# A change to a kernel

A Trainium2 kernel in raw Bass. Each change is traced through the code before it is run; then its result is given, and at the end why.

## The inputs

From the reference program:

~~~python
kernel_name = 'mk_recurrent_d1_jaxref_r4_831326'
_drawn_inputs = setup_inputs
def setup_inputs(seed: int=0):
    np.random.seed(seed)
    _w = jnp.asarray
    def _L0_attn_setup():
        import jax, jax.numpy as jnp
        import numpy as np
        from math import sqrt
        EMBED_DIM = 256
        NUM_HEADS = 16
        HEAD_DIM = EMBED_DIM // NUM_HEADS
        CAUSAL = True
        key = jax.random.key(seed)
        ks = jax.random.split(key, 5)
        B, S, E = (2, 512, EMBED_DIM)
        x = jax.random.normal(ks[0], (B, S, E), dtype=jnp.float32)
        scale = 1.0 / sqrt(E)
        Wq = jax.random.normal(ks[1], (E, E), dtype=jnp.float32) * scale
        Wk = jax.random.normal(ks[2], (E, E), dtype=jnp.float32) * scale
        Wv = jax.random.normal(ks[3], (E, E), dtype=jnp.float32) * scale
        Wo = jax.random.normal(ks[4], (E, E), dtype=jnp.float32) * scale
        return {'x': x, 'Wq': Wq, 'Wk': Wk, 'Wv': Wv, 'Wo': Wo}
    _L0_attn_in = _L0_attn_setup()
    def _L0_ffn_setup():
        import jax, jax.numpy as jnp
        import numpy as np
        DIM = 256
        HIDDEN = 768
        SCALE = 1.0 / 127.0
        def _dequant(w_int, dtype):
            return w_int.astype(dtype) * jnp.asarray(SCALE, dtype)
        key = jax.random.key(seed)
        k_x, k_g, k_u, k_d = jax.random.split(key, 4)
        x = jax.random.normal(k_x, (4, 512, DIM), dtype=jnp.float32)
        w_gate = jax.random.randint(k_g, (HIDDEN, DIM), -127, 128, dtype=jnp.int32)
        w_up = jax.random.randint(k_u, (HIDDEN, DIM), -127, 128, dtype=jnp.int32)
        w_down = jax.random.randint(k_d, (DIM, HIDDEN), -127, 128, dtype=jnp.int32)
        return {'x': x, 'w_gate': w_gate, 'w_up': w_up, 'w_down': w_down}
    _L0_ffn_in = _L0_ffn_setup()
    _d = {'L0_attn_x': _L0_attn_in['x'], 'L0_attn_Wq': _L0_attn_in['Wq'], 'L0_attn_Wk': _L0_attn_in['Wk'], 'L0_attn_Wv': _L0_attn_in['Wv'], 'L0_attn_Wo': _L0_attn_in['Wo'], 'L0_ffn_w_gate': _L0_ffn_in['w_gate'], 'L0_ffn_w_up': _L0_ffn_in['w_up'], 'L0_ffn_w_down': _L0_ffn_in['w_down']}
    _x0 = _d['L0_attn_x']
    _d['L0_attn_x'] = jax.random.normal(jax.random.fold_in(jax.random.key(seed), 1), (16, 512, 256), dtype=_x0.dtype)
    del _x0
    return _d
def setup_inputs(seed=0):
    import zlib
    import numpy as np
    out = dict(_drawn_inputs(seed))
    spreads = {}
    factors = {}
    for name, (base, spread) in spreads.items():
        noise = np.random.default_rng([zlib.crc32(name.encode()), seed]).standard_normal(out[name].shape)
        drawn = base * np.exp(spread * noise) if base else spread * noise
        out[name] = jnp.asarray(drawn.astype(out[name].dtype))
    for name, factor in factors.items():
        out[name] = (out[name] * factor).astype(out[name].dtype)
    return out
~~~

## The kernel

This version passes the check below. Parts that the changes do not touch are left out, as marked.

~~~python
import concourse.bass as bass
from concourse import mybir
from contextlib import ExitStack
FP32, F32R, BF16, INT32 = mybir.dt.float32, mybir.dt.float32r, mybir.dt.bfloat16, mybir.dt.int32
ACT = mybir.ActivationFunctionType
ALU = mybir.AluOpType
AX = mybir.AxisListType
P = 128
B, S, E = 16, 512, 256
LOOPS = (B - 3) // 2
H = 16
D = E // H
F = 768
KT = E // P
FT = F // P
TT = S // P
PAIRS = H // 2
HALF = 2 * P
STACK = 64
MROW = STACK - 2
VW = D + 1
SCALE_W = 1.0 / 127.0
SCALE_S = 1.0 / D ** 0.5
EPS = 1e-5
MASKED = -3.0e38
COUNT = dict(
    f_tr=1, f_qk=4, f_v=2, f_gu=FT, f_dn=2, f_op=2, f_mt=2, f_sm=22, f_st=20, f_pv=12,
    d_ln=3, d_rs=1, d_rc=2, d_xn=1, d_xh=1, d_xl=1, d_qh=4, d_ql=4, d_v=2, d_t=FT, d_a=FT, d_h=FT,
    d_hh=FT, d_hl=FT, d_t2=2, d_g=2, d_y=2, d_fin=2, d_nmh=2, d_nml=2, d_sm=22, d_ex=20,
    d_mk=20, d_ov=4, d_on=2, d_oh=2, d_ol=2)
MAXIMA = [(i, range(j, j + together)) for first in (0, PAIRS // 2) for i, together in ((0, 4), (1, 2), (2, 1), (3, 1))
          for j in range(first, first + PAIRS // 2, together)]
PIECES = [[(0, 0, 0)], [(1, 0, 0)], [(0, 1, 0), (0, 3, 384)], [(1, 1, 0), (1, 3, 384)], [(0, 2, 0), (1, 2, 256)]]
RELEASED = dict(tr="d_xl", qk="d_ql", v="d_v", gu="d_h", dn="d_g", op="d_y", mt="d_nml", sm="d_sm", st="d_ex")
WIDTH = dict(tr=2, qk=1, v=1, gu=2, dn=1, op=1, mt=1, sm=2, st=2)
FILL = dict(tr=.5, qk=1.4, v=1.4, gu=1.9, dn=2.8, op=1.4, mt=.1, sm=.2, st=.3, pv=.9, mk=.2)
HELD = dict(tr=2.5, qk=1.2, v=.8, gu=3., dn=1.5, op=1., mt=1., sm=1.6, st=1.3)
RING = 7
def one(kind, ahead, *ks):
    return [(kind, ahead, k) for k in ks]
def beats():
    maxima = {0: one("sm", 0, 17), 1: one("sm", 0, 18), 2: one("sm", 0, 19, 20), 3: one("sm", 0, 21), 4: [],
              5: one("sm", 1, 0), 6: one("sm", 1, 1, 2), 7: one("sm", 1, 3, 4), 8: one("sm", 1, 5), 9: one("sm", 1, 6),
              10: one("sm", 1, 7, 8), 11: one("sm", 1, 9, 10), 12: one("sm", 1, 11), 13: one("sm", 1, 12),
              14: one("sm", 1, 13, 14), 15: one("sm", 1, 15, 16)}
    halved = {0: one("ga", 0, 5), 1: one("hs", 0, 5), 6: one("ga", 1, 0) + one("hs", 1, 0), 8: one("ga", 1, 1) + one("hs", 1, 1),
              10: one("ga", 1, 2) + one("hs", 1, 2), 13: one("ga", 1, 3) + one("hs", 1, 3), 14: one("ga", 1, 4) + one("hs", 1, 4)}
    fill = {0: one("tr", 1, 0) + one("qk", 1, 0) + one("ld", 2, 0) + one("xr", -1, 0),
            1: one("qk", 1, 1) + one("ls", 1, 0) + one("od", -1, 1),
            2: one("ls", 1, 1) + one("or", -1, 1) + one("qk", 1, 2),
            3: one("ls", 1, 2) + one("ob", -1, 1) + one("dn", 0, 1),
            4: one("mt", 0, 1) + one("qk", 1, 3) + one("on", -1, 1),
            5: one("os", -1, 1) + one("ls", 1, 3) + one("gu", 1, 0),
            6: one("op", -1, 0),
            7: one("gu", 1, 1),
            8: one("od", 0, 0) + one("op", -1, 1) + one("v", 1, 0) + one("la", 2, 0),
            9: one("or", 0, 0) + one("gu", 1, 2),
            10: one("ob", 0, 0) + one("v", 1, 1),
            11: one("on", 0, 0) + one("dn", 1, 0),
            12: one("os", 0, 0) + one("mt", 1, 0) + one("gu", 1, 3),
            13: one("lb", 2, 0) + one("gu", 1, 4),
            14: [],
            15: one("gu", 1, 5)}
    units = []
    for n in range(16):
        g, r = divmod(n, 4)
        units += one("st", 0, *[5 * g + u for u in ((0, 1), (2, 3), (4,), ())[r]]) + maxima[n]
        units += one("pv", 0, 3 * g + r - 1) if r else []
        units += [u for u in halved.get(n, []) if u[0] == "ga"]
        units += [("mk", ahead, k) for _, ahead, k in maxima[n]]
        units += [u for u in halved.get(n, []) if u[0] == "hs"] + fill[n]
    return units
def banked(units):
    free, out = [0.] * RING, []
    for now in range(3):
        free, out, held, now = [max(0., t - 100.) for t in free], [], {}, 0.
        for kind, ahead, k in units:
            if kind in WIDTH:
                w = WIDTH[kind]
                spots = range(0, RING - 1, 2) if w == 2 else (6, 4, 5, 2, 3, 0, 1)
                at = min(spots, key=lambda n: max([now] + free[n:n + w]))
                held[kind, k] = banks = tuple(range(at, at + w))
                now = max([now] + free[at:at + w]) + FILL[kind]
                free[at:at + w] = [now + HELD[kind]] * w
            else:
                banks = held.get((dict(mk="sm", ga="gu").get(kind), k), ())
                now += FILL.get(kind, 0.)
            out.append((kind, ahead, k, banks))
        free = [t - now + 100. for t in free]
    return [(kind, ahead, k, banks or held.get((dict(ga="gu").get(kind), k), ())) for kind, ahead, k, banks in out]
PERIOD = banked(beats())
def schedule(last=True, current=True, following=True, after_next=True):
    kept = {-1: last, 0: current, 1: following, 2: after_next}
    return [u for u in PERIOD if kept[u[1]]]
def build(nc, x, wqT, wkT, wvT, woT, wgT, wuT, wdT, out, scratch_o, scratch_r):
    with ExitStack() as ctx:
        def sb(name, shape, dt=FP32):
            return ctx.enter_context(nc.sbuf_tensor(name, shape, dt))
        def sem(name):
            return ctx.enter_context(nc.semaphore(name))
        W = {w: [sb(f"w{w}_{part}", [P, k, n]) for part in ("hi", "lo")]
             for w, k, n in (("k", KT, E), ("q", KT, E), ("v", KT, E), ("g", KT, F), ("u", KT, F), ("d", FT, E), ("o", KT, E))}
        XR = sb("x_again", [P, TT, E])
        XIN = sb("x_in", [P, TT, E])
        XN = sb("xn", [P, TT, E])
        STATS = sb("stats", [P, TT, 6])
        MV = sb("mv", [P, TT, 2])
        VAR = sb("var", [P, TT])
        RSTD = sb("rstd", [P, TT])
        MINUS_HALF = sb("minus_half", [P, TT])
        XT = [sb(f"xt_{part}", [P, KT, S]) for part in ("hi", "lo")]
        QKP = [sb(f"qk_{part}", [P, 2, S]) for part in ("hi", "lo")]
        QS = [sb(f"q_stack{i}", [P, PAIRS, S]) for i in range(2)]
        KS = [sb(f"k_stack{i}", [P, PAIRS, S]) for i in range(2)]
        V = [sb(f"v{i}", [P, TT, H, VW]) for i in range(2)]
        MX = sb("row_max", [P, 2, P])
        NM = [sb(f"neg_max_{part}", [64, P]) for part in ("hi", "lo")]
        PR = sb("probs", [P, 4, 2, 512])
        O = sb("o", [P, 2, S])
        OC = sb("o_compact", [P, S])
        SUMS = sb("sums", [64, 64])
        RSUMS = sb("sum_reciprocals", [64, 64])
        RDEN = sb("o_reciprocals", [P, S])
        OT = [sb(f"o_{part}", [P, KT, S]) for part in ("hi", "lo")]
        T = sb("tanh", [P, 2, 2 * HALF])
        HF = sb("h", [P, 2, 2 * HALF])
        HT = [sb(f"h_{part}", [P, FT, HALF]) for part in ("hi", "lo")]
        T2 = sb("tanh_out", [P, 2 * E])
        GATES = sb("gates", [P, 2, TT, E])
        G = [GATES[:, i, :, :] for i in range(2)]
        Y = sb("y", [P, 2 * E])
        LOW = sb("low_parts", [P, 4])
        LOW1 = sb("low_parts_all", [1, 1])
        FLAG = sb("low_parts_used", [1, 1], INT32)
        IDF = sb("identity", [P, P])
        IDB = sb("identity_bf16", [P, P], BF16)
        MASK = sb("causal_mask", [P, 4, P], BF16)
        ZERO = sb("zeros", [P, 512], BF16)
        PS = ctx.enter_context(nc.psum_tensor("bank", [P, RING, 512], FP32))
        PVB = ctx.enter_context(nc.psum_tensor("values", [P, 512], FP32))
# ... lines 141 to 143 left out
        s_w = {w: sem(f"s_w{w}") for w in W}
        c_wf, c_wh, c_wl = sem("c_wf"), sem("c_wh"), sem("c_wl")
        s_xr, s_sum, s_rst = sem("s_xr"), sem("s_sum"), sem("s_rst")
        s_x, s_out = sem("s_x"), sem("s_out")
        s_m = [sem(f"s_m{i}") for i in range(2)]
        s_stack = [sem(f"s_stack{i}") for i in range(4)]
        s_ost = [sem(f"s_ost{i}") for i in range(2)]
        s_oc = [sem(f"s_oc{i}") for i in range(2)]
        def r(ap):
            return ap.bitcast(F32R)
        def both(banks):
            return PS[:, banks[0]:banks[0] + 2, :]
        def nth(name, beta, k):
            return beta * COUNT[name] + k + 1
        def wait(e, s, value, apart=False):
            if isinstance(value, int) and value <= 0:
                return
            e.wait_ge(s, value)
            if (apart or e is nc.sync) and not isinstance(value, int):
                e.sem_inc(s_passed, 1)
        def after(e, name, beta, k, apart=False):
            wait(e, sems[name], nth(name, beta, k), apart)
        def signal(ins, name):
            ins.then_inc(sems[name], 1)
# ... lines 168 to 172 left out
        def weights_split(e, beta, w):
            if isinstance(beta, int) and beta == 0:
                wait(e, c_wl, ORDER.index(w) + 1)
        short = [False]
        def u_ld(en, e, beta, par, k, banks, prev):
            if en == "sp":
                after(e, "d_xn", beta - 1, 0)
                e.dma_start(XIN[:], x[beta].rearrange("(t p) e -> p t e", p=P)).then_inc(s_x, 16)
        def u_xr(en, e, beta, par, k, banks, prev):
            if en == "sp":
                wait(e, s_out, 32 * beta)
                e.dma_start(XR[:], x[beta].rearrange("(t p) e -> p t e", p=P)).then_inc(s_xr, 16)
        def u_la(en, e, beta, par, k, banks, prev):
            if en == "dve":
                wait(e, s_x, 16 * (beta + 1))
                for t in range(TT):
                    last = e.bn_stats(STATS[:, t, :], XIN[:, t, :])
# ... lines 190 to 199 left out
        def u_lb(en, e, beta, par, k, banks, prev):
            if en == "dve":
                after(e, "d_rs", beta, 0)
                after(e, "f_tr", beta - 1, 0)
                for t in range(TT):
                    last = e.tensor_scalar(XN[:, t, :], XIN[:, t, :], MV[:, t, 0:1], RSTD[:, t:t + 1],
                                           ALU.subtract, ALU.mult)
                signal(last, "d_xn")
        def u_tr(en, e, beta, par, k, banks, prev):
            if en == "pe":
                after(e, "d_xn", beta, 0)
                prev(e)
                for kt in range(KT):
                    for t in range(TT):
                        last = e.transpose(PS[:, banks[kt], t * P:(t + 1) * P], XN[:, t, kt * P:(kt + 1) * P], IDF[:])
                signal(last, "f_tr")
            elif en == "act":
                after(e, "f_tr", beta, 0)
                signal(e.activation(r(XT[0][:]), both(banks), ACT.Copy), "d_xh")
            elif en == "dve":
                after(e, "d_xh", beta, 0)
                signal(e.tensor_tensor(r(XT[1][:]), both(banks), XT[0][:], ALU.subtract), "d_xl")
        def u_qk(en, e, beta, par, k, banks, prev):
            w, m, slot = "kqkq"[k], k // 2, k % 2
            if en == "pe":
                after(e, "d_xl", beta, 0)
                weights_split(e, beta, w)
                prev(e)
                for t in range(KT):
                    last = parts_product(PS[:, banks[0], :], [part[:, t, m * P:(m + 1) * P] for part in W[w]],
                                         [part[:, t, :] for part in XT], t == 0, t == KT - 1)
                signal(last, "f_qk")
            elif en == "act":
                after(e, "f_qk", beta, k)
                wait(e, s_stack[(k + 2) % 4], 96 * (beta + m))
                signal(e.activation(r(QKP[0][:, slot, :]), PS[:, banks[0], :], ACT.Copy), "d_qh")
            elif en == "dve":
                after(e, "d_qh", beta, k)
                signal(e.tensor_tensor(r(QKP[1][:, slot, :]), PS[:, banks[0], :], QKP[0][:, slot, :], ALU.subtract), "d_ql")
        def u_ls(en, e, beta, par, k, banks, prev):
            if en == "sp":
                m, slot = k // 2, k % 2
                after(e, "d_ql", beta, k)
                half = slice(m * PAIRS // 2, (m + 1) * PAIRS // 2)
                stack, order = ((KS[par], (0, 0, 1)), (QS[par], (0, 1, 0)))[slot]
                for n, part in enumerate(order):
                    for parity in range(2):
                        at = 64 * parity + D * n
                        e.dma_start(stack[at:at + D, half, :], QKP[part][64 * parity:64 * parity + 64, slot, :])\
                         .then_inc(s_stack[k], 16)
        def u_v(en, e, beta, par, k, banks, prev):
            if en == "pe":
                weights_split(e, beta, "v")
                prev(e)
                for j in range(2):
                    t = 2 * k + j
                    for kt in range(KT):
                        last = parts_product(PS[:, banks[0], j * E:(j + 1) * E], [part[:, kt, t * P:(t + 1) * P] for part in XT],
                                             [part[:, kt, :] for part in W["v"]], kt == 0, kt == KT - 1)
                signal(last, "f_v")
            elif en == "act":
                after(e, "f_v", beta, k)
                signal(e.activation(V[par][:, 2 * k:2 * k + 2, :, 0:D].rearrange("p t h d -> p (t h) d"),
                                    PS[:, banks[0], :].rearrange("p (h d) -> p h d", d=D), ACT.Copy), "d_v")
        def u_gu(en, e, beta, par, k, banks, prev):
            half, pair = divmod(k, FT // 2)
            if en == "pe":
# ... lines 267 to 273 left out
                                                 [part[:, kt, f * P:(f + 1) * P] for part in W[w]],
                                                 [part[:, kt, half * HALF:(half + 1) * HALF] for part in XT],
                                                 kt == 0, kt == KT - 1, ((0, 0), (0, 1), (1, 0))[:2 if short[0] else 3])
                signal(last, "f_gu")
            elif en == "act":
                after(e, "f_gu", beta, k)
                after(e, "d_h", beta, k - 2)
                signal(e.activation(T[:, k % 2, :], PS[:, banks[0], :], ACT.Tanh, scale=0.5 * SCALE_W), "d_t")
        def u_ga(en, e, beta, par, k, banks, prev):
            slot = k % 2
            if en == "dve":
                after(e, "d_t", beta, k)
                signal(e.scalar_tensor_tensor(out=T[:, slot, :], in0=T[:, slot, :], scalar=1.0, in1=PS[:, banks[0], :],
                                              op0=ALU.add, op1=ALU.mult), "d_a")
                after(e, "d_a", beta, k)
                after(e, "d_hl", beta, k - 2)
                signal(e.scalar_tensor_tensor(out=HF[:, slot, :], in0=PS[:, banks[1], :], scalar=0.5 * SCALE_W * SCALE_W,
                                              in1=T[:, slot, :], op0=ALU.mult, op1=ALU.mult), "d_h")
        def u_hs(en, e, beta, par, k, banks, prev):
            f, slot = 2 * (k % (FT // 2)), k % 2
            if en == "act":
# ... lines 295 to 299 left out
                after(e, "d_hh", beta, k)
                signal(e.tensor_tensor(r(HT[1][:, f:f + 2, :]).rearrange("p f s -> p (f s)"), HF[:, slot, :],
                                       HT[0][:, f:f + 2, :].rearrange("p f s -> p (f s)"), ALU.subtract), "d_hl")
        def u_dn(en, e, beta, par, k, banks, prev):
            if en == "pe":
                after(e, "d_hl", beta, FT // 2 * (k + 1) - 1)
                weights_split(e, beta, "d")
                prev(e)
                for j in range(2):
                    for f in range(FT):
                        last = parts_product(PS[:, banks[0], j * E:(j + 1) * E], [part[:, f, j * P:(j + 1) * P] for part in HT],
                                             [part[:, f, :] for part in W["d"]], f == 0, f == FT - 1,
                                             ((0, 0), (1, 0), (0, 1))[:2 if short[0] else 3])
                signal(last, "f_dn")
            elif en == "act":
                after(e, "f_dn", beta, k)
                after(e, "d_g", beta, k - 1)
                signal(e.activation(T2[:], PS[:, banks[0], :], ACT.Tanh, scale=0.5 * SCALE_W), "d_t2")
            elif en == "dve":
                after(e, "d_t2", beta, k)
                signal(e.scalar_tensor_tensor(out=G[par][:, 2 * k:2 * k + 2, :].rearrange("p t e -> p (t e)"), in0=T2[:],
                                              scalar=1.0, in1=PS[:, banks[0], :], op0=ALU.add, op1=ALU.mult), "d_g")
        def u_sm(en, e, beta, par, k, banks, prev):
            i, pairs = MAXIMA[k]
            keys, half = P * (i + 1), k // (len(MAXIMA) // 2)
            if en == "pe":
                if k % (len(MAXIMA) // 2) == 0:
                    for which in range(2):
                        wait(e, s_stack[2 * half + which], 96 * (beta + 1))
                prev(e)
                for j, pair in enumerate(pairs):
                    for parity, n in enumerate(banks):
                        low = 64 * parity
                        nc.tensor.matmul(PS[:, n, j * keys:(j + 1) * keys],
                                         r(QS[par][low:low + MROW, pair, i * P:(i + 1) * P]),
                                         r(KS[par][low:low + MROW, pair, 0:keys]), start=j == 0, stop=False,
                                         skip_group_check=True)
        def u_mk(en, e, beta, par, k, banks, prev):
            i, pairs = MAXIMA[k]
            keys, n, half = P * (i + 1), len(pairs), k // (len(MAXIMA) // 2)
            if en == "pe":
                for m in banks:
                    scores = PS[:, m, 0:n * keys].rearrange("p (n t) -> p n t", n=n)
                    last = nc.tensor.matmul(scores[:, :, i * P:keys], IDB[:], MASK[:, 0:n, :], start=False, stop=True,
                                            skip_group_check=True)
                signal(last, "f_sm")
            elif en == "dve":
                after(e, "f_sm", beta, k)
                at = pairs[0] % (PAIRS // 2)
                rows = MX[:, half, 32 * half:32 * half + 32].rearrange("p (b n i) -> p b n i", b=2, i=TT)[:, :, at:at + n, i]
                scores = PS[:, banks[0]:banks[0] + 2, 0:n * keys].rearrange("p b (n t) -> p b n t", n=n)
                signal(e.tensor_reduce(rows, scores, axis=AX.X, op=ALU.max), "d_sm")
        def u_mt(en, e, beta, par, k, banks, prev):
# ... lines 353 to 355 left out
                signal(e.transpose(PS[:, banks[0], 0:P], MX[:, k, :], IDF[:]), "f_mt")
            elif en == "act":
                after(e, "f_mt", beta, k)
                wait(e, s_m[k], 64 * beta)
                signal(e.activation(r(NM[0][half, :]), PS[half, banks[0], 0:P], ACT.Copy, scale=-1.0), "d_nmh")
            elif en == "dve":
                after(e, "d_nmh", beta, k)
                signal(e.scalar_tensor_tensor(out=r(NM[1][half, :]), in0=PS[half, banks[0], 0:P], scalar=-1.0, in1=NM[0][half, :],
                                              op0=ALU.mult, op1=ALU.subtract), "d_nml")
            elif en == "sp":
                after(e, "d_nml", beta, k)
                for parity in range(2):
                    for part in range(2):
                        row = 64 * parity + MROW + part
                        e.dma_start(QS[par][row:row + 1, 4 * k:4 * k + 4, :].rearrange("o a (i s) -> o (a i) s", i=TT),
                                    NM[part][32 * k + 16 * parity:32 * k + 16 * parity + 16, :]).then_inc(s_m[k], 16)
        def u_st(en, e, beta, par, k, banks, prev):
            g, kind = divmod(k, len(PIECES))
            if en == "pe":
                if k % 10 == 0:
                    wait(e, s_m[k // 10], 64 * (beta + 1))
                prev(e)
                for cp, j, at in PIECES[kind]:
                    for parity, n in enumerate(banks):
                        low, pair, w = 64 * parity, 2 * g + cp, S - j * P
                        last = nc.tensor.matmul(PS[:, n, at:at + w], r(KS[par][low:low + STACK, pair, j * P:(j + 1) * P]),
                                                r(QS[par][low:low + STACK, pair, j * P:S]), start=True, stop=True)
                signal(last, "f_st")
            elif en == "act":
                before, kind_before = divmod(k - 4, len(PIECES))
                after(e, "f_pv", beta, 3 * before + kind_before // 2)
                after(e, "f_st", beta, k)
                signal(e.activation(PR[:, k % 4, :, :], both(banks), ACT.Exp, scale=SCALE_S), "d_ex")
            elif en == "pool":
                after(e, "d_ex", beta, k, apart=True)
                for starts in (((0, 2, 512),), ((0, 2, 512),), ((0, 2, 512), (384, 2, 512)),
                               ((0, 2, 512), (384, 2, 512)), ((0, 4, 256),))[kind]:
                    at, many, apart = starts
                    diag = PR[:, k % 4, :, :].rearrange("p b s -> p (b s)").rearrange("p (m s) -> p m s", s=apart)[:, :, at:at + P]
                    last = e.affine_select(out=diag, in_=diag, compare_op=ALU.is_ge, fill=0.0, base=0,
                                           pattern=[[0, many], [1, P]], channel_multiplier=-1)
                signal(last, "d_mk")
# ... lines 398 to 422 left out
        def heads8(k):
            return scratch_o[k * 2 * P:(k + 1) * 2 * P, :].rearrange("(h r) s -> h r s", r=32)
# ... lines 425 to 438 left out
        def u_ob(en, e, beta, par, k, banks, prev):
            if en == "sp":
                wait(e, s_rst, 32 * beta + 16 * (k + 1))
                e.dma_start(RDEN[:], scratch_r[k].rearrange("h (o s) -> h o s", o=1).to_broadcast([8, D, S])).then_inc(s_oc[k], 16)
        def u_on(en, e, beta, par, k, banks, prev):
            if en == "pool":
                wait(e, s_oc[k], 32 * (beta + 1))
                signal(e.tensor_tensor(OC[:], OC[:], RDEN[:], ALU.mult), "d_on")
        def u_os(en, e, beta, par, k, banks, prev):
            if en == "act":
                after(e, "d_on", beta, k)
# ... lines 450 to 453 left out
        def u_op(en, e, beta, par, k, banks, prev):
# ... lines 455 to 462 left out
                signal(last, "f_op")
            elif en == "dve":
                after(e, "f_op", beta, k)
                after(e, "d_fin", beta, k - 1)
                signal(e.scalar_tensor_tensor(out=Y[:], in0=PS[:, banks[0], :], scalar=0.5 * SCALE_W,
                                              in1=G[par][:, 2 * k:2 * k + 2, :].rearrange("p t e -> p (t e)"),
                                              op0=ALU.mult, op1=ALU.mult), "d_y")
            elif en == "pool":
                after(e, "d_y", beta, k)
                if k == 0:
                    wait(e, s_xr, 16 * (beta + 1))
                rows = XR[:, 2 * k:2 * k + 2, :].rearrange("p t e -> p (t e)")
                signal(e.tensor_tensor(rows, Y[:], rows, ALU.add), "d_fin")
            elif en == "sp":
                after(e, "d_fin", beta, k)
                e.dma_start(out[beta].rearrange("(t p) e -> p t e", p=P)[:, 2 * k:2 * k + 2, :],
                            XR[:, 2 * k:2 * k + 2, :]).then_inc(s_out, 16)
        def u_wt(en, e, beta, par, k, banks, prev):
            w, src, stage, free = WEIGHTS[k]
            if en == "sp":
                wait(e, c_wl, free)
                dst = stage if src.dtype == FP32 else stage.bitcast(INT32)
                e.dma_start(dst.rearrange("p (t n) -> p t n", t=src.shape[0] // P),
                            src.rearrange("(t p) n -> p t n", p=P)).then_inc(s_w[w], 16)
            elif en == "act":
                if src.dtype == FP32:
                    e.wait_ge(s_w[w], 16)
                else:
                    e.wait_ge(c_wf, "gud".index(w) + 1)
                e.activation(r(W[w][0][:]).rearrange("p t n -> p (t n)"), stage, ACT.Copy).then_inc(c_wh, 1)
            elif en == "dve":
                e.wait_ge(s_w[w], 16)
# ... lines 495 to 497 left out
                e.tensor_tensor(r(W[w][1][:]).rearrange("p t n -> p (t n)"), stage,
                                W[w][0][:].rearrange("p t n -> p (t n)"), ALU.subtract).then_inc(c_wl, 1)
        def u_fl(en, e, beta, par, k, banks, prev):
            if en == "dve" and k == 0:
                e.wait_ge(c_wl, len(W))
# ... lines 503 to 507 left out
            elif en == "dve":
                e.wait_ge(s_flag, 5)
                e.tensor_reduce(LOW1[:], PVB[0:1, 0:P], axis=AX.X, op=ALU.max).then_inc(s_flag, 1)
                e.wait_ge(s_flag, 6)
                e.tensor_scalar(FLAG[:], LOW1[:], 0.0, None, ALU.is_gt).then_inc(s_flag, 1)
            elif en == "pe" and k == 1:
                e.wait_ge(s_flag, 4)
                e.transpose(PVB[0:1, 0:P], LOW[:, 3:4], IDF[:]).then_inc(s_flag, 1)
        UNIT = dict(wt=u_wt, ld=u_ld, xr=u_xr, la=u_la, lb=u_lb, tr=u_tr, qk=u_qk, ls=u_ls, v=u_v, gu=u_gu, ga=u_ga, hs=u_hs,
                    fl=u_fl, dn=u_dn, sm=u_sm, mk=u_mk, mt=u_mt, st=u_st, pv=u_pv, od=u_od, ob=u_ob, on=u_on, os=u_os, op=u_op)
        UNIT["or"] = u_or
        def step(en, e, b, parity, units, users):
            for kind, ahead, k, banks in units:
                def prev(e, *also, banks=banks, ahead=ahead):
                    latest = {u[0]: u for u in sorted([users[n] for n in banks if n in users] + [(kind, ahead, k) for kind, k in also])}
                    for last, last_ahead, last_k in latest.values():
                        after(e, RELEASED[last], b + last_ahead, last_k)
                UNIT[kind](en, e, b + ahead, (parity + ahead) % 2, k, banks, prev)
                if kind in RELEASED:
                    users.update((n, (kind, ahead, k)) for n in banks)
            return {n: (kind, ahead - 1, k) for n, (kind, ahead, k) in users.items()}
        stage_p = PR[:].rearrange("p a b c -> p (a b c)")
        stage_g = GATES[:].rearrange("p a t e -> p (a t e)")
        WEIGHTS = [
# ... lines 532 to 534 left out
        ORDER = [w for w, *_ in WEIGHTS]
        def first_step(en, e):
            for kind in ("ld", "la", "lb"):
                UNIT[kind](en, e, 0, 0, 0, (), None)
            if en == "pool":
                for v in V:
                    e.memset(v[:], 1.0).then_inc(s_const, 1)
                for i in range(2):
                    e.memset(KS[i][:], 1.0).then_inc(s_const, 1)
                    e.memset(QS[i][:], 0.0).then_inc(s_const, 1)
                e.memset(MX[:], 0.0).then_inc(s_const, 1)
            for k in ((0, 1, 2, 3, 4, 5) if en == "sp" else (0, 1)):
                u_wt(en, e, 0, 0, k, (), None)
            if en == "sp":
                e.wait_ge(s_const, 14)
            units = schedule(last=False, current=False)
            at = {(kind, k): i for i, (kind, _, k, _) in enumerate(units)}
            before = {at["mk", 0]: ("wt", ()), at["gu", 0]: ("wt", (2, 3)), at["v", 0]: ("wt", (4, 5)), at["dn", 0]: ("wt", (6,)), at["mt", 0]: ("fl", (0,))}
            users, start = {}, 0
            for i in sorted(before):
                users = step(en, e, -1, 1, units[start:i], users)
                users = {n: (kind, ahead + 1, k) for n, (kind, ahead, k) in users.items()}
# ... lines 557 to 580 left out
        def run(en, e):
            users = first_step(en, e)
            if en == "sp":
                e.wait_ge(s_const, 15)
            if en in ("act", "sp"):
                wait(e, c_wl, len(W))
            if en != "pe":
                later_steps(en, e, users)
                return
            e.wait_ge(s_const, 15)
            e.wait_ge(s_flag, 7)
            large = e.value_load(FLAG[0:1, 0:1], min_val=0, max_val=1)
            with e.If(large):
                short[0] = False
                later_steps(en, e, dict(users))
            with e.Else():
                short[0] = True
                later_steps(en, e, dict(users))
        block = ctx.enter_context(nc.Block())
        @block.gpsimd
        def _(e):
            e.memset(IDF[:], 0.0).then_inc(s_const, 1)
            e.memset(IDB[:], 0.0).then_inc(s_const, 1)
            e.memset(MASK[:], 0.0).then_inc(s_const, 1)
            e.memset(ZERO[:], 0.0).then_inc(s_const, 1)
            e.memset(MINUS_HALF[:], -0.5).then_inc(s_const, 1)
            e.wait_ge(s_const, 5)
            for m in (IDF, IDB):
                e.affine_select(out=m[:], in_=m[:], compare_op=ALU.not_equal, fill=1.0, base=0,
                                pattern=[[-1, P]], channel_multiplier=1).then_inc(s_const, 1)
            e.affine_select(out=MASK[:], in_=MASK[:], compare_op=ALU.is_ge, fill=MASKED, base=0,
                            pattern=[[0, 4], [-1, P]], channel_multiplier=1).then_inc(s_const, 1)
            run("pool", e)
        @block.sync
        def _(e):
            run("sp", e)
            e.wait_ge(s_out, 32 * B)
        @block.scalar
        def _(e):
            run("act", e)
        @block.vector
        def _(e):
            run("dve", e)
        @block.tensor
        def _(e):
            e.wait_ge(s_const, 8)
            nc.tensor.matmul(PVB[:], ZERO[:, 0:P], ZERO[:], start=True, stop=True).then_inc(s_fixed, 1)
            run("pe", e)
_IN = [("x", "L0_attn_x"), ("wqT", "L0_attn_Wq"), ("wkT", "L0_attn_Wk"), ("wvT", "L0_attn_Wv"), ("woT", "L0_attn_Wo"),
       ("wgT", "L0_ffn_w_gate"), ("wuT", "L0_ffn_w_up"), ("wdT", "L0_ffn_w_down")]
def kernel(**inputs):
# ... lines 632 to 636 left out
    for name, source in _IN:
# ... lines 638 to 643 left out
        args.append(nc.dram_tensor(name, a.shape, mybir.dt.from_np(a.dtype), kind="ExternalInput").ap())
    out = nc.dram_tensor("out", [B, S, E], FP32, kind="ExternalOutput").ap()
    scratch_o = nc.dram_tensor("scratch_o", [H * 32, S], FP32).ap()
    scratch_r = nc.dram_tensor("scratch_r", [KT, 8, S], FP32).ap()
# ... lines 648 to 651 left out
~~~

## The check

Each version is built for the chip and then run in the instruction-level simulator with its race detector on. The run must end, and the outputs must be finite and agree with the reference within bounds. A version can fail by a data race, a semaphore race, a deadlock, NaN or inf, wrong values, a read of memory that it has not written, or a refusal by the build. The simulator fills memory that was never written with NaN and refuses most reads of bytes that still belong to an earlier tile.

## Change 1, to the kernel above

~~~diff
--- before.py
+++ after.py
@@ -17,14 +17,14 @@
 PAIRS = H // 2
 HALF = 2 * P
 STACK = 64
-MROW = STACK - 2
+MROW = 3
 VW = D + 1
 SCALE_W = 1.0 / 127.0
 SCALE_S = 1.0 / D ** 0.5
 EPS = 1e-5
 MASKED = -3.0e38
 COUNT = dict(
-    f_tr=1, f_qk=4, f_v=2, f_gu=FT, f_dn=2, f_op=2, f_mt=2, f_sm=22, f_st=20, f_pv=12,
+    f_tr=1, f_qk=4, f_v=2, f_gg=FT, f_gu=FT, f_dn=2, f_op=2, f_mt=2, f_sm=22, f_st=20, f_pv=12,
     d_ln=3, d_rs=1, d_rc=2, d_xn=1, d_xh=1, d_xl=1, d_qh=4, d_ql=4, d_v=2, d_t=FT, d_a=FT, d_h=FT,
     d_hh=FT, d_hl=FT, d_t2=2, d_g=2, d_y=2, d_fin=2, d_nmh=2, d_nml=2, d_sm=22, d_ex=20,
     d_mk=20, d_ov=4, d_on=2, d_oh=2, d_ol=2)
@@ -43,32 +43,29 @@
               5: one("sm", 1, 0), 6: one("sm", 1, 1, 2), 7: one("sm", 1, 3, 4), 8: one("sm", 1, 5), 9: one("sm", 1, 6),
               10: one("sm", 1, 7, 8), 11: one("sm", 1, 9, 10), 12: one("sm", 1, 11), 13: one("sm", 1, 12),
               14: one("sm", 1, 13, 14), 15: one("sm", 1, 15, 16)}
-    halved = {0: one("ga", 0, 5), 1: one("hs", 0, 5), 6: one("ga", 1, 0) + one("hs", 1, 0), 8: one("ga", 1, 1) + one("hs", 1, 1),
-              10: one("ga", 1, 2) + one("hs", 1, 2), 13: one("ga", 1, 3) + one("hs", 1, 3), 14: one("ga", 1, 4) + one("hs", 1, 4)}
-    fill = {0: one("tr", 1, 0) + one("qk", 1, 0) + one("ld", 2, 0) + one("xr", -1, 0),
-            1: one("qk", 1, 1) + one("ls", 1, 0) + one("od", -1, 1),
-            2: one("ls", 1, 1) + one("or", -1, 1) + one("qk", 1, 2),
-            3: one("ls", 1, 2) + one("ob", -1, 1) + one("dn", 0, 1),
-            4: one("mt", 0, 1) + one("qk", 1, 3) + one("on", -1, 1),
-            5: one("os", -1, 1) + one("ls", 1, 3) + one("gu", 1, 0),
-            6: one("op", -1, 0),
-            7: one("gu", 1, 1),
-            8: one("od", 0, 0) + one("op", -1, 1) + one("v", 1, 0) + one("la", 2, 0),
+    halved = {0: one("hs", 0, 5), 6: one("hs", 1, 0), 8: one("hs", 1, 1), 10: one("hs", 1, 2), 14: one("hs", 1, 3), 15: one("hs", 1, 4)}
+    fill = {0: one("qk", 1, 0) + one("ld", 2, 0) + one("xr", -1, 0),
+            1: one("od", -1, 1) + one("ls", 1, 0) + one("qk", 1, 1),
+            2: one("or", -1, 1) + one("ls", 1, 1) + one("qk", 1, 2),
+            3: one("ls", 1, 2) + one("qk", 1, 3) + one("ob", -1, 1),
+            4: one("mt", 0, 1) + one("dn", 0, 1) + one("ls", 1, 3),
+            5: one("gu", 1, 0),
+            6: one("on", -1, 1) + one("v", 1, 0),
+            7: one("os", -1, 1) + one("gu", 1, 1) + one("la", 2, 0),
+            8: one("od", 0, 0) + one("op", -1, 0),
             9: one("or", 0, 0) + one("gu", 1, 2),
-            10: one("ob", 0, 0) + one("v", 1, 1),
-            11: one("on", 0, 0) + one("dn", 1, 0),
-            12: one("os", 0, 0) + one("mt", 1, 0) + one("gu", 1, 3),
-            13: one("lb", 2, 0) + one("gu", 1, 4),
-            14: [],
-            15: one("gu", 1, 5)}
+            10: one("ob", 0, 0) + one("lb", 2, 0) + one("op", -1, 1),
+            11: one("v", 1, 1),
+            12: one("mt", 1, 0) + one("on", 0, 0) + one("dn", 1, 0),
+            13: one("gu", 1, 3),
+            14: one("os", 0, 0) + one("gu", 1, 4),
+            15: one("zr", 0, 0) + one("gu", 1, 5) + one("tr", 2, 0)}
     units = []
     for n in range(16):
         g, r = divmod(n, 4)
         units += one("st", 0, *[5 * g + u for u in ((0, 1), (2, 3), (4,), ())[r]]) + maxima[n]
         units += one("pv", 0, 3 * g + r - 1) if r else []
-        units += [u for u in halved.get(n, []) if u[0] == "ga"]
-        units += [("mk", ahead, k) for _, ahead, k in maxima[n]]
-        units += [u for u in halved.get(n, []) if u[0] == "hs"] + fill[n]
+        units += [("mk", ahead, k) for _, ahead, k in maxima[n]] + halved.get(n, []) + fill[n]
     return units
 def banked(units):
     free, out = [0.] * RING, []
@@ -83,11 +80,11 @@
                 now = max([now] + free[at:at + w]) + FILL[kind]
                 free[at:at + w] = [now + HELD[kind]] * w
             else:
-                banks = held.get((dict(mk="sm", ga="gu").get(kind), k), ())
+                banks = held.get((dict(mk="sm").get(kind), k), ())
                 now += FILL.get(kind, 0.)
             out.append((kind, ahead, k, banks))
         free = [t - now + 100. for t in free]
-    return [(kind, ahead, k, banks or held.get((dict(ga="gu").get(kind), k), ())) for kind, ahead, k, banks in out]
+    return out
 PERIOD = banked(beats())
 def schedule(last=True, current=True, following=True, after_next=True):
     kept = {-1: last, 0: current, 1: following, 2: after_next}
@@ -102,14 +99,13 @@
              for w, k, n in (("k", KT, E), ("q", KT, E), ("v", KT, E), ("g", KT, F), ("u", KT, F), ("d", FT, E), ("o", KT, E))}
         XR = sb("x_again", [P, TT, E])
         XIN = sb("x_in", [P, TT, E])
-        XN = sb("xn", [P, TT, E])
         STATS = sb("stats", [P, TT, 6])
         MV = sb("mv", [P, TT, 2])
         VAR = sb("var", [P, TT])
         RSTD = sb("rstd", [P, TT])
         MINUS_HALF = sb("minus_half", [P, TT])
         XT = [sb(f"xt_{part}", [P, KT, S]) for part in ("hi", "lo")]
-        QKP = [sb(f"qk_{part}", [P, 2, S]) for part in ("hi", "lo")]
+        QKP = [sb(f"qk_{part}", [P, 4, S]) for part in ("hi", "lo")]
         QS = [sb(f"q_stack{i}", [P, PAIRS, S]) for i in range(2)]
         KS = [sb(f"k_stack{i}", [P, PAIRS, S]) for i in range(2)]
         V = [sb(f"v{i}", [P, TT, H, VW]) for i in range(2)]
@@ -125,10 +121,7 @@
         T = sb("tanh", [P, 2, 2 * HALF])
         HF = sb("h", [P, 2, 2 * HALF])
         HT = [sb(f"h_{part}", [P, FT, HALF]) for part in ("hi", "lo")]
-        T2 = sb("tanh_out", [P, 2 * E])
         GATES = sb("gates", [P, 2, TT, E])
-        G = [GATES[:, i, :, :] for i in range(2)]
-        Y = sb("y", [P, 2 * E])
         LOW = sb("low_parts", [P, 4])
         LOW1 = sb("low_parts_all", [1, 1])
         FLAG = sb("low_parts_used", [1, 1], INT32)
@@ -144,7 +137,7 @@
         s_w = {w: sem(f"s_w{w}") for w in W}
         c_wf, c_wh, c_wl = sem("c_wf"), sem("c_wh"), sem("c_wl")
         s_xr, s_sum, s_rst = sem("s_xr"), sem("s_sum"), sem("s_rst")
-        s_x, s_out = sem("s_x"), sem("s_out")
+        s_x, s_out, s_zero = sem("s_x"), sem("s_out"), sem("s_zero")
         s_m = [sem(f"s_m{i}") for i in range(2)]
         s_stack = [sem(f"s_stack{i}") for i in range(4)]
         s_ost = [sem(f"s_ost{i}") for i in range(2)]
@@ -176,7 +169,7 @@
         short = [False]
         def u_ld(en, e, beta, par, k, banks, prev):
             if en == "sp":
-                after(e, "d_xn", beta - 1, 0)
+                after(e, "f_tr", beta - 1, 0)
                 e.dma_start(XIN[:], x[beta].rearrange("(t p) e -> p t e", p=P)).then_inc(s_x, 16)
         def u_xr(en, e, beta, par, k, banks, prev):
             if en == "sp":
@@ -200,9 +193,8 @@
         def u_lb(en, e, beta, par, k, banks, prev):
             if en == "dve":
                 after(e, "d_rs", beta, 0)
-                after(e, "f_tr", beta - 1, 0)
                 for t in range(TT):
-                    last = e.tensor_scalar(XN[:, t, :], XIN[:, t, :], MV[:, t, 0:1], RSTD[:, t:t + 1],
+                    last = e.tensor_scalar(XIN[:, t, :], XIN[:, t, :], MV[:, t, 0:1], RSTD[:, t:t + 1],
                                            ALU.subtract, ALU.mult)
                 signal(last, "d_xn")
         def u_tr(en, e, beta, par, k, banks, prev):
@@ -211,7 +203,7 @@
                 prev(e)
                 for kt in range(KT):
                     for t in range(TT):
-                        last = e.transpose(PS[:, banks[kt], t * P:(t + 1) * P], XN[:, t, kt * P:(kt + 1) * P], IDF[:])
+                        last = e.transpose(PS[:, banks[kt], t * P:(t + 1) * P], XIN[:, t, kt * P:(kt + 1) * P], IDF[:])
                 signal(last, "f_tr")
             elif en == "act":
                 after(e, "f_tr", beta, 0)
@@ -220,7 +212,7 @@
                 after(e, "d_xh", beta, 0)
                 signal(e.tensor_tensor(r(XT[1][:]), both(banks), XT[0][:], ALU.subtract), "d_xl")
         def u_qk(en, e, beta, par, k, banks, prev):
-            w, m, slot = "kqkq"[k], k // 2, k % 2
+            w, m = "kqkq"[k], k // 2
             if en == "pe":
                 after(e, "d_xl", beta, 0)
                 weights_split(e, beta, w)
@@ -231,22 +223,19 @@
                 signal(last, "f_qk")
             elif en == "act":
                 after(e, "f_qk", beta, k)
-                wait(e, s_stack[(k + 2) % 4], 96 * (beta + m))
-                signal(e.activation(r(QKP[0][:, slot, :]), PS[:, banks[0], :], ACT.Copy), "d_qh")
+                wait(e, s_stack[k], 48 * beta)
+                signal(e.activation(r(QKP[0][:, k, :]), PS[:, banks[0], :], ACT.Copy), "d_qh")
             elif en == "dve":
                 after(e, "d_qh", beta, k)
-                signal(e.tensor_tensor(r(QKP[1][:, slot, :]), PS[:, banks[0], :], QKP[0][:, slot, :], ALU.subtract), "d_ql")
+                signal(e.tensor_tensor(r(QKP[1][:, k, :]), PS[:, banks[0], :], QKP[0][:, k, :], ALU.subtract), "d_ql")
         def u_ls(en, e, beta, par, k, banks, prev):
             if en == "sp":
-                m, slot = k // 2, k % 2
+                m = k // 2
                 after(e, "d_ql", beta, k)
                 half = slice(m * PAIRS // 2, (m + 1) * PAIRS // 2)
-                stack, order = ((KS[par], (0, 0, 1)), (QS[par], (0, 1, 0)))[slot]
+                stack, order = ((KS[par], (0, 0, 1)), (QS[par], (0, 1, 0)))[k % 2]
                 for n, part in enumerate(order):
-                    for parity in range(2):
-                        at = 64 * parity + D * n
-                        e.dma_start(stack[at:at + D, half, :], QKP[part][64 * parity:64 * parity + 64, slot, :])\
-                         .then_inc(s_stack[k], 16)
+                    e.dma_start(stack[n:P:4, half, :], QKP[part][:, k, :]).then_inc(s_stack[k], 16)
         def u_v(en, e, beta, par, k, banks, prev):
             if en == "pe":
                 weights_split(e, beta, "v")
@@ -274,17 +263,17 @@
                                                  [part[:, kt, f * P:(f + 1) * P] for part in W[w]],
                                                  [part[:, kt, half * HALF:(half + 1) * HALF] for part in XT],
                                                  kt == 0, kt == KT - 1, ((0, 0), (0, 1), (1, 0))[:2 if short[0] else 3])
-                signal(last, "f_gu")
-            elif en == "act":
-                after(e, "f_gu", beta, k)
+                    signal(last, "f_gg" if w == "g" else "f_gu")
+            elif en == "act":
+                after(e, "f_gg", beta, k)
                 after(e, "d_h", beta, k - 2)
                 signal(e.activation(T[:, k % 2, :], PS[:, banks[0], :], ACT.Tanh, scale=0.5 * SCALE_W), "d_t")
-        def u_ga(en, e, beta, par, k, banks, prev):
-            slot = k % 2
-            if en == "dve":
+            elif en == "dve":
+                slot = k % 2
                 after(e, "d_t", beta, k)
                 signal(e.scalar_tensor_tensor(out=T[:, slot, :], in0=T[:, slot, :], scalar=1.0, in1=PS[:, banks[0], :],
                                               op0=ALU.add, op1=ALU.mult), "d_a")
+                after(e, "f_gu", beta, k)
                 after(e, "d_a", beta, k)
                 after(e, "d_hl", beta, k - 2)
                 signal(e.scalar_tensor_tensor(out=HF[:, slot, :], in0=PS[:, banks[1], :], scalar=0.5 * SCALE_W * SCALE_W,
@@ -300,6 +289,8 @@
                 after(e, "d_hh", beta, k)
                 signal(e.tensor_tensor(r(HT[1][:, f:f + 2, :]).rearrange("p f s -> p (f s)"), HF[:, slot, :],
                                        HT[0][:, f:f + 2, :].rearrange("p f s -> p (f s)"), ALU.subtract), "d_hl")
+        def gate(par, k):
+            return GATES[:, par, 2 * k:2 * k + 2, :].rearrange("p t e -> p (t e)")
         def u_dn(en, e, beta, par, k, banks, prev):
             if en == "pe":
                 after(e, "d_hl", beta, FT // 2 * (k + 1) - 1)
@@ -313,26 +304,28 @@
                 signal(last, "f_dn")
             elif en == "act":
                 after(e, "f_dn", beta, k)
-                after(e, "d_g", beta, k - 1)
-                signal(e.activation(T2[:], PS[:, banks[0], :], ACT.Tanh, scale=0.5 * SCALE_W), "d_t2")
+                after(e, "d_fin", beta - 2, k)
+                signal(e.activation(gate(par, k), PS[:, banks[0], :], ACT.Tanh, scale=0.5 * SCALE_W), "d_t2")
             elif en == "dve":
                 after(e, "d_t2", beta, k)
-                signal(e.scalar_tensor_tensor(out=G[par][:, 2 * k:2 * k + 2, :].rearrange("p t e -> p (t e)"), in0=T2[:],
-                                              scalar=1.0, in1=PS[:, banks[0], :], op0=ALU.add, op1=ALU.mult), "d_g")
+                signal(e.scalar_tensor_tensor(out=gate(par, k), in0=gate(par, k), scalar=1.0, in1=PS[:, banks[0], :],
+                                              op0=ALU.add, op1=ALU.mult), "d_g")
         def u_sm(en, e, beta, par, k, banks, prev):
             i, pairs = MAXIMA[k]
             keys, half = P * (i + 1), k // (len(MAXIMA) // 2)
             if en == "pe":
                 if k % (len(MAXIMA) // 2) == 0:
                     for which in range(2):
-                        wait(e, s_stack[2 * half + which], 96 * (beta + 1))
+                        wait(e, s_stack[2 * half + which], 48 * (beta + 1))
+                    if half == 0:
+                        wait(e, s_zero, 16 * (beta - 1))
                 prev(e)
                 for j, pair in enumerate(pairs):
                     for parity, n in enumerate(banks):
                         low = 64 * parity
                         nc.tensor.matmul(PS[:, n, j * keys:(j + 1) * keys],
-                                         r(QS[par][low:low + MROW, pair, i * P:(i + 1) * P]),
-                                         r(KS[par][low:low + MROW, pair, 0:keys]), start=j == 0, stop=False,
+                                         r(QS[par][low:low + STACK, pair, i * P:(i + 1) * P]),
+                                         r(KS[par][low:low + STACK, pair, 0:keys]), start=j == 0, stop=False,
                                          skip_group_check=True)
         def u_mk(en, e, beta, par, k, banks, prev):
             i, pairs = MAXIMA[k]
@@ -356,7 +349,7 @@
                 signal(e.transpose(PS[:, banks[0], 0:P], MX[:, k, :], IDF[:]), "f_mt")
             elif en == "act":
                 after(e, "f_mt", beta, k)
-                wait(e, s_m[k], 64 * beta)
+                wait(e, s_m[k], 32 * beta)
                 signal(e.activation(r(NM[0][half, :]), PS[half, banks[0], 0:P], ACT.Copy, scale=-1.0), "d_nmh")
             elif en == "dve":
                 after(e, "d_nmh", beta, k)
@@ -364,16 +357,20 @@
                                               op0=ALU.mult, op1=ALU.subtract), "d_nml")
             elif en == "sp":
                 after(e, "d_nml", beta, k)
-                for parity in range(2):
-                    for part in range(2):
-                        row = 64 * parity + MROW + part
-                        e.dma_start(QS[par][row:row + 1, 4 * k:4 * k + 4, :].rearrange("o a (i s) -> o (a i) s", i=TT),
-                                    NM[part][32 * k + 16 * parity:32 * k + 16 * parity + 16, :]).then_inc(s_m[k], 16)
+                for part in range(2):
+                    e.dma_start(QS[par][MROW + 32 * part:P:64, 4 * k:4 * k + 4, :].rearrange("o a (i s) -> o (a i) s", i=TT),
+                                NM[part][half, :]).then_inc(s_m[k], 16)
+        def u_zr(en, e, beta, par, k, banks, prev):
+            if en == "sp":
+                after(e, "f_st", beta, 19)
+                e.dma_start(QS[par][MROW:P:32, :, :].rearrange("p a (i s) -> p (a i) s", i=2),
+                            ZERO[0:4, :].bitcast(FP32).rearrange("p (o s) -> p o s", o=1).to_broadcast([4, 2 * PAIRS, 256]))\
+                 .then_inc(s_zero, 16)
         def u_st(en, e, beta, par, k, banks, prev):
             g, kind = divmod(k, len(PIECES))
             if en == "pe":
                 if k % 10 == 0:
-                    wait(e, s_m[k // 10], 64 * (beta + 1))
+                    wait(e, s_m[k // 10], 32 * (beta + 1))
                 prev(e)
                 for cp, j, at in PIECES[kind]:
                     for parity, n in enumerate(banks):
@@ -463,16 +460,14 @@
                 signal(last, "f_op")
             elif en == "dve":
                 after(e, "f_op", beta, k)
-                after(e, "d_fin", beta, k - 1)
-                signal(e.scalar_tensor_tensor(out=Y[:], in0=PS[:, banks[0], :], scalar=0.5 * SCALE_W,
-                                              in1=G[par][:, 2 * k:2 * k + 2, :].rearrange("p t e -> p (t e)"),
-                                              op0=ALU.mult, op1=ALU.mult), "d_y")
+                signal(e.scalar_tensor_tensor(out=gate(par, k), in0=PS[:, banks[0], :], scalar=0.5 * SCALE_W,
+                                              in1=gate(par, k), op0=ALU.mult, op1=ALU.mult), "d_y")
             elif en == "pool":
                 after(e, "d_y", beta, k)
                 if k == 0:
                     wait(e, s_xr, 16 * (beta + 1))
                 rows = XR[:, 2 * k:2 * k + 2, :].rearrange("p t e -> p (t e)")
-                signal(e.tensor_tensor(rows, Y[:], rows, ALU.add), "d_fin")
+                signal(e.tensor_tensor(rows, gate(par, k), rows, ALU.add), "d_fin")
             elif en == "sp":
                 after(e, "d_fin", beta, k)
                 e.dma_start(out[beta].rearrange("(t p) e -> p t e", p=P)[:, 2 * k:2 * k + 2, :],
@@ -513,8 +508,8 @@
             elif en == "pe" and k == 1:
                 e.wait_ge(s_flag, 4)
                 e.transpose(PVB[0:1, 0:P], LOW[:, 3:4], IDF[:]).then_inc(s_flag, 1)
-        UNIT = dict(wt=u_wt, ld=u_ld, xr=u_xr, la=u_la, lb=u_lb, tr=u_tr, qk=u_qk, ls=u_ls, v=u_v, gu=u_gu, ga=u_ga, hs=u_hs,
-                    fl=u_fl, dn=u_dn, sm=u_sm, mk=u_mk, mt=u_mt, st=u_st, pv=u_pv, od=u_od, ob=u_ob, on=u_on, os=u_os, op=u_op)
+        UNIT = dict(wt=u_wt, ld=u_ld, xr=u_xr, la=u_la, lb=u_lb, tr=u_tr, qk=u_qk, ls=u_ls, v=u_v, gu=u_gu, hs=u_hs,
+                    fl=u_fl, dn=u_dn, sm=u_sm, mk=u_mk, mt=u_mt, zr=u_zr, st=u_st, pv=u_pv, od=u_od, ob=u_ob, on=u_on, os=u_os, op=u_op)
         UNIT["or"] = u_or
         def step(en, e, b, parity, units, users):
             for kind, ahead, k, banks in units:
@@ -536,6 +531,8 @@
         def first_step(en, e):
             for kind in ("ld", "la", "lb"):
                 UNIT[kind](en, e, 0, 0, 0, (), None)
+            first = [banks for kind, _, _, banks in PERIOD if kind == "tr"][0]
+            u_tr(en, e, 0, 0, 0, first, lambda e: None)
             if en == "pool":
                 for v in V:
                     e.memset(v[:], 1.0).then_inc(s_const, 1)
@@ -549,8 +546,8 @@
                 e.wait_ge(s_const, 14)
             units = schedule(last=False, current=False)
             at = {(kind, k): i for i, (kind, _, k, _) in enumerate(units)}
-            before = {at["mk", 0]: ("wt", ()), at["gu", 0]: ("wt", (2, 3)), at["v", 0]: ("wt", (4, 5)), at["dn", 0]: ("wt", (6,)), at["mt", 0]: ("fl", (0,))}
-            users, start = {}, 0
+            before = {at["mk", 0]: ("wt", ()), at["gu", 0]: ("wt", (2, 3)), at["v", 0]: ("wt", (4, 5)), at["dn", 0]: ("wt", (6,)), at["gu", FT - 1]: ("fl", (0,))}
+            users, start = {n: ("tr", 1, 0) for n in first}, 0
             for i in sorted(before):
                 users = step(en, e, -1, 1, units[start:i], users)
                 users = {n: (kind, ahead + 1, k) for n, (kind, ahead, k) in users.items()}
~~~

### Trace

1. Hunks in order.
   - `MROW` 62→3, and `f_gg=FT` joins COUNT.
   - `beats`: `ga` is dropped, `tr` becomes ahead 2 at the end of beat 15, `zr` is added, and, among others, v, on, os, op, la, lb, dn, mt, qk, ls, gu and hs move.
   - `banked` loses the ga lookup.
   - `XN`, `T2`, `Y` and `G` are removed; QKP gets 4 slots; `s_zero` is new.
   - `u_ld` waits f_tr instead of d_xn. `u_lb` normalises XIN in place, and `u_tr` reads XIN.
   - `u_qk`/`u_ls`: slot k, three DMAs to `stack[n:P:4]`, 48 per beta.
   - `u_gu`: f_gg/f_gu split, with the DVE work merged in.
   - `u_dn`/`u_op` work inside `gate(par, k)`.
   - `u_sm` contracts 64 rows and waits s_zero. `u_mt` issues two DMAs. `u_zr` clears rows. `u_st` waits 32 per beta.
   - `first_step` runs `u_tr` for beta 0, seeds `users`, and moves fl to `("gu", FT - 1)`.

2. Space. XN 4096 B, T2 2048 B and Y 2048 B leave; QKP gains 2 tensors × 2 slots × 2048 B = 8192 B. The net change is 0.

3. Does the new stack layout keep the meaning? The old DMA sent source partition 64·parity+4d+pair to row 64·parity+16n+d. The new one maps source 4a+pair to row n+4a, with a=16·parity+d, so the row is 64·parity+4d+n. Element count: 32·4·512 = 128·512. K and Q use the same row order (KS parts 0,0,1 and QS parts 0,1,0), so the contraction is the same set of products. Rows 3 mod 4 stay ones in KS and zero in QS. Partition steps sit in dim 0, which is what the Trainium skill's SBUF page demands.

4. Negated maxima. `QS[par][MROW + 32 * part:P:64]` gives rows 3, 67 for part 0 and 35, 99 for part 1. The source is `NM[part][half, :]` with 32 partitions (`half` is on an omitted line), filling 2×16×128, parity outermost as before. KS has ones there, so st adds both parts.

5. Are those four rows zero whenever `sm` now contracts them? For beta 0 and 1 the QS memset holds, ordered through SP's `s_const, 14`, then ls, then s_stack. For beta=2, sm k=0 waits s_zero ≥ 16, which is zr(0). For beta=9 it waits 128, which is zr(0..7). Half 1 (k≥11) reads pairs 4..7, while mt(beta,0) at beat 12 writes pairs 0..3. mt(beta,1) comes at beat 4 after sm 21 at beat 3, and needs the maxima first. The rows are zero for every sm.

6. zr hazards. It waits `f_st` (beta,19); st 19 is at beat 14 and zr at beat 15. That increment follows all PE reads of QS[par] for this beta. Its rows 3, 35, 67, 99 never meet ls rows 0..2 mod 4. mt(beta+2) overwrites them, but d_nml(beta+2) follows sm(beta+2), which waited for zr(beta). Mixed increments: zr(beta-1) needs f_st(beta-1,19), and PE reaches that only after passing sm(beta,0)'s wait for 16·(beta-1), so no later increment can satisfy it. The source `ZERO[0:4, :].bitcast(FP32)` is 4×256 broadcast to [4,16,256]; the destination `p (a i) s` is [4,16,256], fp32 to fp32. A repeated source is allowed. ZERO is covered by `s_const, 15` on SP.

7. s_stack and s_m counts. Three DMAs give 48 and two give 32. `wait(e, s_stack[k], 48 * beta)` on ACT holds qk(beta,k) until every earlier ls finished, so later increments cannot mix in; QKP[1] follows d_qh. ACT's `s_m[k], 32 * beta` does the same for NM. sm's 48·(beta+1) and st's 32·(beta+1) match.

8. XIN in place. ld(beta) waits f_tr(beta-1); that is PE's last read and implies d_xn. la waits s_x, lb waits d_rs, tr waits d_xn. In step b: ld at 0, la at 7, lb at 10, tr at 15, all for beta b+2. For the first trips, `first_step` does beta 0 entirely, then b=-1 loads and transposes beta 1. lb's input and output are the same pattern. Some la lines are omitted.

9. XT overwrite. tr(b+2) comes after gu(b+1,5) in the same fill list. Matmuls complete in program order, so f_tr proves that gu's XT reads are over before ACT writes XT[0]. DVE's earlier XT[0] read came before d_xl, which qk awaited.

10. Bank bookkeeping. `users = {n: ("tr", 1, 0) ...}` with b=-1 waits d_xl of beta 0. At step end tr (2) becomes (1), the same convention. In the last steps `after_next` drops tr together with ld. The steady-loop treatment of `users` is in omitted lines.

11. gu split. ACT reads bank 0 after f_gg while PE may write bank 1: separate banks, no collision. DVE adds `f_gu` before bank 1. Release stays d_h, which follows d_a and d_t. The enclosing loops are partly omitted; the signal's indentation places it one level inside, giving six increments each if that loop runs over w. Is d_hl(k-2) always issued earlier? gu 2 at 9 needs hs 0 at 6; gu 4 at 14 needs hs 2 at 10; gu 5 at 15 needs hs 3 at 14; gu 0 needs the earlier beta's hs 4 at 15; gu 1 at 7 needs hs 5 at 0. All precede. dn 0 at 12 follows hs 2; dn 1 at 4 follows hs 5.

12. Gates. ACT writes after d_fin(beta-2,k): dn(b+1,0) at beat 12 needs op(b-1,0) at beat 8; dn(b,1) at beat 4 needs op(b-2,1) from the previous step. Values: beta=2,k=0 gives 1; beta=1,k=1 gives 0. DVE follows d_t2, Pool follows d_y, d_fin closes. The lost `d_fin` and `d_g` waits protected Y and T2, which are gone. op's read of d_g's result relies on PE's release wait for the dn bank, before f_op.

13. Weights staged in GATES. ACT now makes the first write to gate(0,0), where DVE used to. f_dn follows `weights_split(e, beta, "d")`, so the split of d and everything before it has finished. Whether a later weight stages there is in omitted WEIGHTS lines. Sizes suggest k+q+v+g+o = 3584 columns fit in PR and u = 1536 in GATES, which would leave nothing unread at dn.

14. Deadlock search. mk 0 (5), gu 0 (5), v 0 (6), dn 0 (12), gu 5 (15) stay in rising order. mt 0 now precedes dn 0; leaving fl at mt would have made DVE wait for seven splits before doing the seventh, but fl moved to gu 5. os -1 1 (7) precedes op -1 0 (8); od<or<ob<on<os holds for both k. Every printed wait names an earlier unit or an earlier engine of the same unit.

15. Weighing. No printed line gives a fault. The riskiest new access is sm's read of rows 3, 35, 67 and 99, closed by `wait(e, s_zero, 16 * (beta - 1))` with zr's `after(e, "f_st", beta, 19)`. What remains is the omitted staging and loop lines. The forecast is a pass.

Verdict before the run: it passes the check (chance of passing: 83 in 100).

### Result

The version failed with a semaphore race.

~~~text
SemaphoreRace: The program ends on core 0 but no engine of the core is ordered after these semaphore increments. Wait for each on core 0 before the program ends (a plain Pool drain also waits for Pool's own DMAs):
  semaphore $157 s_zero: SP (I-1196) (incremented it to 240), SP (I-1237) (incremented it to 256)
~~~

## Trying a fix

The message says that the program ends with two increments of `s_zero` unordered: SP's I-1196 to 240 and I-1237 to 256. Each `u_zr` adds 16, so these are the fifteenth and sixteenth, for beta 14 and 15. The only wait on `s_zero` is `wait(e, s_zero, 16 * (beta - 1))` in `u_sm`. With B = 16 its largest count is 224, at beta 15, which covers zr(0) to zr(13). The added `u_zr` has no reader two betas later for the last two. SP's closing `e.wait_ge(s_out, 32 * B)` counts the output DMAs only. A repair can order both completions before the end. SP can wait for 16 * B there, leaving the schedule unchanged. The changed `s_stack` and `s_m` already have consumers at their full counts, 768 and 512.

~~~diff
--- before.py
+++ after.py
@@ -613,4 +613,5 @@
             run("sp", e)
             e.wait_ge(s_out, 32 * B)
+            e.wait_ge(s_zero, 16 * B)
         @block.scalar
         def _(e):
~~~

SP ends only after `s_zero` reaches 256, the total of sixteen clears, so both increments named are ordered before the end. The count is reachable because the message itself shows 256. SP has issued every clear by then, so the wait cannot close a cycle, and no space is added. What remains is a wrong value or another unordered increment that this message hid; the ordering of the other printed semaphores makes a pass likely. Chance of passing: 90 in 100.

The patched version passed the check.

The run confirms that the closing wait clears the message and that the outputs agree; it does not cover a chip, on which the patched version was not run. The patch cures the fault: SP stays until all sixteen clears have finished. It gives up no overlap between betas. Leaving out the last two clears, whose rows no printed line reads, should also do (not run), but the steps that issue them are partly left out.

## Why change 1 failed

The deciding rule comes from the message: before the program ends, some engine must be ordered after each DMA's increment. The message shows that the `s_out` wait does not stand in for the clears' increments.

Before the change no clear was needed: `u_sm` contracted only the first 62 rows of each stack, which left out the rows of the negated maxima, and `s_zero` did not exist.

No later read of the rows cleared by zr(14) and zr(15) is printed, so nothing printed lets these two clears change the outputs. Whether a late write or increment would disturb whatever uses the core next is unclear (not run).

The trace in hindsight. The false step is 15, with "No printed line gives a fault" and the forecast of a pass: the printed lines of `u_zr`, `u_sm` and the SP block give this one. Step 5 tried `wait(e, s_zero, 16 * (beta - 1))` at beta=2 and beta=9 and never at the last beta. Of the semaphore, step 6 asked only whether a later increment could satisfy the wait early. It was assumed that a semaphore whose waits are safe is finished with.

Step 7 matched the changed semaphores, where `48 * (beta + 1)` and `32 * (beta + 1)` do reach the final count, but did not put `s_zero` to the same test. Step 15 even named the `s_zero` wait as the riskiest access's closing line, which it is for the read, not for the program's end.

Step 13 guessed at the omitted `WEIGHTS` lines from sizes and left them open; step 15 then took them and the loop lines for all that remained. The patched version passed with those lines untouched.

To carry over. When a change adds increments of a semaphore or takes away waits on one, compare the largest value any engine waits for with the final count. A wait that trails by design, such as `16 * (beta - 1)`, leaves the last increments, where DMAs make them, for a wait before the program's end, unless some engine is ordered after them in another way.
